# A change to a kernel

A Trainium2 kernel in raw Bass. Each change is traced through the code before it is run; then its result is given, and at the end why.

## The inputs

From the reference program:

~~~python
kernel_name = 'mk_early_fusion_d1_tok_img768_r4_c4f79b'
~~~

The reference program's inputs, by name, type and shape:

~~~text
x: float32 [4, 3, 96, 96]
txt: float32 [4, 512, 192]
L0_tok_curve: int32 [256, 2]
L0_tok_proj_w: float32 [192, 3]
L0_tok_proj_b: float32 [192]
L0_attn_Wq: float32 [192, 768]
L0_attn_Wk: float32 [192, 768]
L0_attn_Wv: float32 [192, 384]
L0_attn_Wg: float32 [192, 384]
L0_attn_Wo: float32 [384, 192]
L0_attn_gn_weight: float32 [384]
L0_attn_gn_bias: float32 [384]
L0_ffn_P: float32 [8, 192, 16]
L0_ffn_C: float32 [8, 64, 16]
L0_ffn_W1: float32 [8, 64, 16, 32]
L0_ffn_b1: float32 [8, 64, 32]
L0_ffn_W2: float32 [8, 64, 32, 16]
L0_ffn_b2: float32 [8, 64, 16]
L0_ffn_G1: float32 [128, 64]
L0_ffn_g1b: float32 [64]
L0_ffn_G2: float32 [64, 192]
L0_ffn_g2b: float32 [192]
~~~

## The kernel

This version passes the check below. Parts that the changes do not touch are left out, as marked.

~~~python
from contextlib import ExitStack
import concourse.bass as bass
from concourse import mybir
F32 = mybir.dt.float32
BF16 = mybir.dt.bfloat16
I32 = mybir.dt.int32
ALU = mybir.AluOpType
ACT = mybir.ActivationFunctionType
AXX = mybir.AxisListType.X
P = 128
B, CIN, IMG = 4, 3, 96
NPATCH, TXT, D = 256, 512, 192
D2 = D - P
T = NPATCH + TXT
CH = T // P
TILES = B * CH
PAIRS = TILES // 2
H, DQK, DV = 6, 128, 64
QK = H * DQK
HV = H * DV
VP = HV // P
S, R, M, TOPK, HID, GH = 8, 16, 64, 4, 32, 64
BLK = 512
NBLK = B * T // BLK
NIT = NBLK * 4
# ... lines 26 to 31 stand in the diff
def ds(start, size):
    return bass.ds(start, size)
def fused_layer(nc, t):
    out = t["out"]
    w1_parts = nc.dram_tensor("w1_parts", (3, P, M * HID), BF16, kind="Internal").ap()
    b1_parts = nc.dram_tensor("b1_parts", (3, P, P), BF16, kind="Internal").ap()
    z_parts = nc.dram_tensor("z_parts", (3, P, B * T), BF16, kind="Internal").ap()
    w_parts = nc.dram_tensor("w_parts", (3, S * M, B * T), BF16, kind="Internal").ap()
    with ExitStack() as ctx:
        def alloc(stack, name, shape, dt=F32):
            return stack.enter_context(nc.sbuf_tensor(name, shape, dt))
        def sb(name, shape, dt=F32):
            return alloc(ctx, name, shape, dt)
        def sem(name):
            return ctx.enter_context(nc.semaphore(name))
        h = sb("h", [P, TILES + 2, D])
        ident = sb("ident", [P, P])
        stats = sb("stats", [P, TILES + 2, 6])
        mean = sb("mean", [P, TILES + 2])
        rstd = sb("rstd", [P, TILES + 2])
        gns = sb("gns", [P, TILES, VP, 6])
        lns = sb("lns", [P, 4, TILES + 2])
        with ExitStack() as region:
# ... lines 55 to 61 stand in the diff
            sc = alloc(region, "sc", [P, S, M + 4])
            mr = alloc(region, "mr", [P, S, M + 4])
            dist = alloc(region, "dist", [P, S * M + S * TOPK])
            taken = alloc(region, "taken", [P, S, M])
            wn = alloc(region, "wn", [P, S, M])
        gap = ctx.enter_context(nc.sbuf_tensor("region_one", [P, 2 * TILES * VP * P], F32))
        with ExitStack() as region:
# ... lines 69 to 74 left out
            t2 = alloc(region, "t2", [P, 4, H, DQK])
            qkT = alloc(region, "qkT", [P, 4, H, P])
            pT = alloc(region, "pT", [P, 2, H, P])
            vn = alloc(region, "vn", [P, 2, H, DV])
            state = alloc(region, "state", [P, 2, H, DV])
# ... lines 80 to 86 stand in the diff
            iota_p = alloc(region, "iota_p", [P, 1])
            iota_x = alloc(region, "iota_x", [P, IMG])
            row_hot = alloc(region, "row_hot", [IMG, NPATCH])
            col_hot = alloc(region, "col_hot", [P, 2, IMG])
# ... lines 91 to 93 left out
        w1st = sb("w1st", [P, S, M * HID], BF16)
        zT = sb("zT", [P, B * T])
        w2cur = sb("w2cur", [P, 8, 4, 32])
        b2w = sb("b2w", [P, 4, P])
        sel = sb("sel", [96, 8, P], BF16)
        cblk = sb("cblk", [P, S * M])
        pw = sb("pw", [P, 2, P])
        g1 = sb("g1", [P, 2, GH])
        g1b = sb("g1b", [GH, 1])
        g2 = sb("g2", [GH + 1, D])
        uT = sb("uT", [GH + 1, BLK])
        wo = sb("wo", [P, VP, D])
        gnw = sb("gnw", [P, VP])
        gnb = sb("gnb", [P, VP])
        halves = sb("halves", [P, P])
        gmv = sb("gmv", [P, B, VP, 2])
# ... lines 110 to 116 stand in the diff
        top8 = sb("top8", [P, S, 8])
        top4 = sb("top4", [P, S, TOPK])
        norm = sb("norm", [P, 2, S])
# ... lines 120 to 133 stand in the diff
            return ps[p0:p1, n * 512 + a:n * 512 + b]
        block = ctx.enter_context(nc.Block())
        names = ("ld_img ld_text ld_attn ld_late ld_w1 ld_scr st_w1 st_z zero hot seen picked_s pix_t pixt_s img image "
                 "st1 ln_var ln_std ln_done xn_d xn_t xn_e "
                 "q0 q1 k0 k1 v0 v1 g0 g1s rq0 rq1 rk0 rk1 ve0 ve1 ge0 ge1 aq0 aq1 ak0 ak1 tq0 tq1 tk0 tk1 "
                 "eq0 eq1 ek0 ek1 sc0 sc1 m0 m1 st0s st1s o0 o1 oe0 oe1 se0 se1 reset dchain "
                 "gn_in gn_m gn_dev gn_v gn_std gn_done yn yg_d wo_s res "
# ... lines 141 to 150 stand in the diff
        def settle(eng):
            eng.wait_ge(s["ready"], 1)
        @block.sync
        def _(sp):
            sp.dma_start(curve_bc[:, :, :], _bcast(t["curve"], IMG)).then_inc(s["ld_img"], 16)
# ... lines 156 to 161 left out
            sp.dma_start(ident[:, :], t["ident"]).then_inc(s["ld_img"], 16)
            for b in range(B):
# ... lines 164 to 188 stand in the diff
                             w1_parts[k].rearrange("(s r) n -> r s n", r=R)).then_inc(s["ld_scr"], 16)
# ... lines 190 to 200 stand in the diff
                    sp.dma_start(w_parts[k, :, ds(tile * P, P)].rearrange("(g p) n -> p g n", p=P),
                                 wp[:, k, :, :]).then_inc(s["w_stored"], 16)
            def load_stack(i, par, blk, a, kt):
                for n, k in enumerate((0, 0, 1, 0, 2, 1)):
                    sp.dma_start(zst[R * n:R * n + R, ds(par, 1), :, :].rearrange("p o j n -> p (o j) n"),
                                 z_parts[k, ds(a * (4 * R), 4 * R), ds(blk * BLK, BLK)]
                                 .rearrange("(j r) n -> r j n", r=R)).then_inc(s["stack"], 16)
                for k in range(3):
                    sp.dma_start(wst[32 * k:32 * k + 32, ds(par, 1), :, :].rearrange("p o j n -> p (o j) n"),
                                 _gate_rows(w_parts, k, a, kt, blk)).then_inc(s["stack"], 16)
            def load_w2(i, combo, half):
# ... lines 212 to 240 stand in the diff
                    sp.wait_ge(s["fin_h"], LENT + blk + 1)
                    for x in range(2):
                        sp.dma_start(out[ds(bb * 2 + x, 1), ds(cb * 2 * P, 2 * P), :]
                                     .rearrange("o (k p) e -> p (o k) e", p=P),
                                     h[:, ds(blk * 4 + x, 3), :][:, 0:3:2, :]).then_inc(s["stored"], 16)
            sp.wait_ge(s["stored"], 16 * 2 * NBLK)
        @block.tensor
        def _(pe):
            pe.wait_ge(s["ld_img"], 16 * 7)
            pe.wait_ge(s["hot"], 1)
            for n in range(2):
                for k in range(3):
                    mm = pe.matmul(bank(3 * n + k, 0, 384), row_hot[:, n * P:n * P + P],
# ... lines 254 to 256 left out
            for n in range(2):
                mm = pe.transpose(bank(6, n * P, n * P + P, 0, B * CIN + 1), pix[:, n, :], ident[:, :])
            mm.then_inc(s["pix_t"], 1)
            pe.wait_ge(s["pixt_s"], 1)
            for n in range(2):
                for k in range(2):
                    mm = pe.matmul(bank(2 * n + k, 0, 384), pixT[:, n, :], wblk[:, 384 * k:384 * k + 384],
                                   start=True, stop=True)
            mm.then_inc(s["img"], 1)
            def xn_turn(n):
                pe.wait_ge(s["xn_d"], n + 1)
                for x in range(2):
                    pe.transpose(bank(4, x * P, x * P + P), xn[:, x, 0:P], ident[:, :])
                    mm = pe.transpose(bank(4, (2 + x) * P, (3 + x) * P, 0, D2), xn[:, x, P:D], ident[:, :])
# ... lines 271 to 274 left out
            def wide(to, x, col, n, name):
                for a in range(0, n, 512):
# ... lines 277 to 279 left out
                    mm = pe.matmul(bank(to + a // 512, 0, w), xnT[0:D2, x, 1, :], wcat[0:D2, 1, col + a:col + a + w],
                                   start=False, stop=True)
                mm.then_inc(s[name], 1)
            def values_gates(to, x):
                wide(to, x, 2 * QK, HV, f"v{x}")
                for g in range(VP):
                    col = 2 * QK + HV + g * P
# ... lines 287 to 360 left out
            pe.matmul(bank(0, 0, 24), halves[:, :], gmv[:, :, :, :].rearrange("p b g k -> p (b g k)"),
                      start=True, stop=True).then_inc(s["gn_m"], 1)
# ... lines 363 to 384 stand in the diff
                pe.wait_ge(s["y_begun"], LENT + tile)
                pe.wait_ge(s["zc"], tile + 1)
                pe.matmul(bank(7), zcur[:, :], cblk[:, :], start=True, stop=True).then_inc(s["s_full"], 1)
            def turn_gates(tile):
                pe.wait_ge(s["p_w"], LENT + tile + 1)
                for g in range(4):
                    mm = pe.transpose(bank(7, g * P, g * P + P),
                                      wn[:, 2 * g:2 * g + 2, :].rearrange("p s m -> p (s m)"), ident[:, :])
# ... lines 393 to 459 stand in the diff
                    mm = pe.matmul(bank(0, 0, 512, 0, GH), g1[:, a, :], ysum[:, ds(i * 2 + a + 1, 1), :]
                                   .rearrange("p o n -> p (o n)"), start=(a == 0), stop=(a == 1))
                mm.then_inc(s["fin_u"], 1)
                pe.wait_ge(s["fin_g"], i + 1)
                pe.wait_ge(s["fin_h"], LENT + i)
                for n in range(4):
                    mm = pe.matmul(bank(1 + n, 0, D), uT[:, n * P:n * P + P], g2[:, :], start=True, stop=True)
# ... lines 467 to 472 stand in the diff
            for n in range(2):
                for k in range(2):
# ... lines 475 to 480 stand in the diff
                act.wait_ge(s["xn_t"], LENT + n + 1)
                act.copy(xnT[:, :, 0, :], bank(4, 0, 2 * P).rearrange("p (x n) -> p x n", x=2))
# ... lines 483 to 488 stand in the diff
                    for x in range(2):
                        act.wait_ge(s["g0" if x == 0 else "g1s"], k + 1)
                        act.activation(gate[:, ds(k * 2 + x, 1), :, :].rearrange("p o g n -> p (o g n)"),
                                       bank(5 + 2 * x, 0, 384), ACT.Silu).then_inc(s[f"ge{x}"], 1)
                    xn_out(k + 1)
                    for x, kind in ((0, 1), (1, 0), (0, 0), (1, 1)):
                        what = "qk"[kind]
                        act.wait_ge(s[f"t{what}{x}"], k + 1)
                        act.wait_ge(s[f"o{x}"], LENT + k)
# ... lines 498 to 540 stand in the diff
                act.wait_ge(s["p_taken"], LENT + tile)
                act.wait_ge(s["p_dist"], LENT + tile)
                act.copy(sc[:, :, 0:M], bank(7).rearrange("p (s m) -> p s m", m=M)).then_inc(s["s_copied"], 1)
            def exps(tile):
                act.wait_ge(s["p_dist"], LENT + tile + 1)
                act.activation(dist[:, :], dist[:, :], ACT.Exp).then_inc(s["e_done"], 1)
            def high_part(tile):
                act.wait_ge(s["t_full"], LENT + tile + 1)
                act.wait_ge(s["w_stored"], LENT + 48 * tile)
                act.copy(wp[:, 0, :, :].rearrange("p g n -> p (g n)"), bank(7)).then_inc(s["hi_done"], 1)
                act.wait_ge(s["b2_full"], LENT + tile)
                act.copy(wT[:, :, :].rearrange("p g n -> p (g n)"), bank(7)).then_inc(s["wT_done"], 1)
            def begin_sums(tile, blk, col):
# ... lines 554 to 572 stand in the diff
                        exps(i + LEAD)
                    if prep and n == 6:
# ... lines 575 to 581 stand in the diff
            with act.Fori(NIT - LEAD, NIT) as i:
                iteration(i, False)
            with act.Fori(0, NBLK) as i:
                act.wait_ge(s["fin_u"], i + 1)
                act.wait_ge(s["fin_o"], LENT + i)
# ... lines 587 to 589 left out
        def _(dve):
            links = [0]
            def link(ins):
                links[0] += 1
                ins.then_inc(s["dchain"], 1)
                dve.wait_ge(s["dchain"], links[0])
            dve.memset(h[:, TILES:TILES + 2, :], 0.0)
            dve.memset(stats[:, TILES:TILES + 2, :], 0.0)
            link(dve.memset(pix[:, :, :], 1.0))
            dve.wait_ge(s["ld_img"], 16 * 7)
            dve.tensor_scalar(row_hot[:, :], curve_bc[:, :, 1], iota_p[0:IMG, 0:1], None, ALU.is_equal).then_inc(s["hot"], 1)
            link(dve.tensor_copy(curve_f[:, :, :], curve_n[:, :, :]))
# ... lines 602 to 607 stand in the diff
                                       ps[:, 3 * n * 512:(3 * n + 3) * 512].rearrange("p (k f) -> p k f", k=3)[:, :, 0:384]
                                       .rearrange("p k (b x) -> p k b x", x=IMG),
                                       _mid2(col_hot[:, n, :], 3, 4), ALU.mult))
                ins = dve.tensor_reduce(pix[:, n, 0:B * CIN], picked.rearrange("p (n x) -> p n x", x=IMG), AXX, ALU.add)
# ... lines 612 to 614 left out
            def moments(n, extra):
# ... lines 616 to 619 left out
                link(dve.tensor_tensor(lns[:, 0, :], lns[:, 1, :], lns[:, 1, :], ALU.mult))
                link(dve.tensor_tensor(lns[:, 1, :], st[:, :, 2], st[:, :, 5], ALU.add))
                link(dve.tensor_scalar(lns[:, 1, :], lns[:, 1, :], 1.0 / D, EPS, ALU.mult, ALU.add))
                dve.scalar_tensor_tensor(lns[:, 2, :], lns[:, 0, :], 0.25, lns[:, 1, :], ALU.mult,
# ... lines 624 to 629 stand in the diff
                dve.bn_stats(stats[:, ds(i, 1), :].rearrange("p o k -> p (o k)"),
                             h[:, ds(i, 1), :].rearrange("p o e -> p (o e)")).then_inc(s["st1"], 1)
            dve.wait_ge(s["st1"], TILES)
            moments(1, 0)
            def xn_make(n):
                dve.wait_ge(s["xn_t"], LENT + n)
                for x in range(2):
                    ins = dve.tensor_scalar(xn[:, x, :], h[:, ds(n * 2 + x, 1), :].rearrange("p o e -> p (o e)"),
# ... lines 638 to 645 left out
            def rotate(x, kind, k, c):
# ... lines 647 to 656 left out
                dve.tensor_tensor(t2[:, n, :, hd:], src[:, :, 0:hd], table(c, 2 * kind + 1, hd, DQK),
                                  ALU.mult).then_inc(s[f"r{what}{x}"], 1)
            def values(x, k, c):
                dve.wait_ge(s[f"v{x}"], k + 1)
# ... lines 661 to 666 stand in the diff
                dve.wait_ge(s["se1"], LENT + bb * CH)
                dve.memset(state[:, :, :, :], 0.0).then_inc(s["reset"], 1)
                with dve.Fori(0, CH) as c:
# ... lines 670 to 692 left out
                    for x in range(2):
                        dve.wait_ge(s[f"oe{x}"], LENT + k + 1)
                        for g in range(VP):
                            ins = dve.bn_stats(gns[:, ds(k * 2 + x, 1), g, :].rearrange("p o k -> p (o k)"),
                                               oT[:, ds(k * 2 + x, 1), g, :].rearrange("p o n -> p (o n)"))
                    ins.then_inc(s["st1"], 1)
            dve.wait_ge(s["st1"], TILES + PAIRS)
            attention_over(dve)
            for b in range(B):
                first = 12 * (b // 2) + b % 2
# ... lines 703 to 711 stand in the diff
            dve.tensor_tensor(gtmp[:, 1, :, :], gtmp[:, 0, :, :], gtmp[:, 0, :, :], ALU.mult).then_inc(s["gn_dev"], 1)
            link(dve.tensor_scalar(gtmp[:, 4, :, :], m1[:, :, :, 1], EPS, None, ALU.add))
            link(dve.tensor_copy(gtmp[:, 5, :, :], m1[:, :, :, 0]))
# ... lines 715 to 765 stand in the diff
                dve.tensor_copy(zcur[:, :], zT[:, ds(tile * P, P)]).then_inc(s["zc"], 1)
            def carry_waits():
                dve.memset(carrier[:, :], 0.0)
            def search(tile):
                dve.wait_ge(s["s_copied"], tile + 1)
                dve.wait_ge(s["p_dist"], LENT + tile)
                dve.wait_ge(s["p_taken"], LENT + tile)
                carry_waits()
                for g in range(S):
                    ins = dve.max(top8[:, g, :], sc[:, g, 0:M])
# ... lines 776 to 782 left out
                for g in range(S):
                    ins = dve.match_replace(mr[:, g, :], top8[:, g, :], sc[:, g, :], TAKEN)
                ins.then_inc(s["t_mr"], 1)
            def normaliser(tile):
                dve.wait_ge(s["e_done"], tile + 1)
                dve.wait_ge(s["p_w"], LENT + tile)
                dve.tensor_reduce(norm[:, 0, :], dist[:, S * M:].rearrange("p (s k) -> p s k", k=TOPK), AXX,
                                  ALU.add).then_inc(s["n_done"], 1)
                dve.wait_ge(s["n_done"], LENT + tile * 3 + 1)
# ... lines 792 to 810 stand in the diff
                dve.wait_ge(s["y_begun"], LENT + begun)
                v = ysum[:, slot, :].rearrange("p o n -> p (o n)")
                dve.tensor_tensor(v, bank(6), v, ALU.add).then_inc(s["y_kept"], 1)
            def iteration(i, prep):
                for n in range(8):
                    for j in range(4):
# ... lines 817 to 834 stand in the diff
            with dve.Fori(NIT - LEAD, NIT) as i:
                iteration(i, False)
            keep_sums(NIT, slice(12, 13), TILES)
            dve.wait_ge(s["y_kept"], LENT + NIT + 1)
            dve.memset(carrier[:, :], 0.0).then_inc(s["fin_y"], NBLK)
# ... lines 840 to 843 left out
                dve.tensor_tensor(v, src, v, ALU.add).then_inc(s["fin_h"], 1)
        @block.gpsimd
        def _(pool):
# ... lines 847 to 857 left out
            def gates(tile):
                pool.wait_ge(s["p_em"], LENT + tile)
                pool.wait_ge(s["n_done"], LENT + tile * 3)
# ... lines 861 to 866 left out
                pool.wait_ge(s["t_mr"], LENT + tile + 1)
                pool.tensor_tensor(taken[:, :, :], sc[:, :, 0:M], mr[:, :, 0:M], ALU.subtract).then_inc(s["p_taken"], 1)
                pool.wait_ge(s["p_taken"], LENT + tile + 1)
                pool.wait_ge(s["e_done"], tile + 1)
                pool.wait_ge(s["t_full"], LENT + tile)
                pool.tensor_tensor(taken[:, :, :], dist[:, 0:S * M].rearrange("p (s m) -> p s m", m=M),
                                   taken[:, :, :], ALU.mult).then_inc(s["p_em"], 1)
# ... lines 874 to 879 stand in the diff
                pool.wait_ge(s["mid_done"], tile + 1)
                pool.tensor_tensor(wp[:, 2, :, :], wr[:, :, :], wp[:, 1, :, :], ALU.subtract).then_inc(s["lo_done"], 1)
            pool.wait_ge(s["ready"], 1)
# ... lines 883 to 895 left out
def constants():
# ... lines 897 to 913 left out
    sel = np.zeros((3, 32, 8, 4, HID))
# ... lines 915 to 930 left out
    cblk = np.zeros((S, R, S, M), f)
# ... lines 932 to 935 left out
    b2 = np.zeros((2, M, 4, 4, 32), f)
    for k in range(S):
        b2[k % 2, :, k // 2, k % 4, 0:R] = g["L0_ffn_b2"][k]
    g1 = np.zeros((4, 32, 2, GH), f)
# ... lines 940 to 964 left out
~~~

## The check

Each version is built for the chip and then run in the instruction-level simulator with its race detector on. The run must end, and the outputs must be finite and agree with the reference within bounds. A version can fail by a data race, a semaphore race, a deadlock, NaN or inf, wrong values, a read of memory that it has not written, or a refusal by the build. The simulator fills memory that was never written with NaN and refuses most reads of bytes that still belong to an earlier tile.

## Change 1, to the kernel above

~~~diff
--- before.py
+++ after.py
@@ -26,6 +26,8 @@
 LEAD = 5
 LENT = 1
 UNITS = 32
+RING = 16
+AHEAD = 6
 TAKEN = -2.0 ** 100
 FILLER = -2.0 ** 101
 EPS = 1e-5
@@ -55,7 +57,6 @@
             oT = alloc(region, "oT", [P, TILES, VP, P])
             gate = alloc(region, "gate", [P, TILES, VP, P])
         with ExitStack() as region:
-            ring = alloc(region, "ring", [P, 8, BLK])
             ysum = alloc(region, "ysum", [P, 13, BLK])
             zst = alloc(region, "zst", [P, 2, 4, BLK], BF16)
             wst = alloc(region, "wst", [P, 2, 4, BLK], BF16)
@@ -80,7 +81,11 @@
             xn = alloc(region, "xn", [P, 2, D])
             xnT = alloc(region, "xnT", [P, 2, 2, P])
             xim = t1[0:IMG, 0:2, :, :].rearrange("p a h d -> p (a h d)")[:, 0:B * CIN * IMG]
-            picked = t2[:, 0:2, :, :].rearrange("p a h d -> p (a h d)")[:, 0:B * CIN * IMG]
+            picked = pT[:, :, :, :].rearrange("p a h d -> p (a h d)")[:, 0:B * CIN * IMG]
+            w1f = t2[:, :, :, :].rearrange("p a h d -> p (a h d)")[:, 0:M * HID]
+            w1p = qkT[:, :, :, :].rearrange("p a h d -> p (a h d)").bitcast(BF16).rearrange("p (k n) -> p k n", k=3)
+            b1f = vn[:, 0, 0:2, :].rearrange("p a h -> p (a h)")
+            b1p = vn[:, 1, :, :].rearrange("p a h -> p (a h)").bitcast(BF16)[:, 0:3 * P].rearrange("p (k n) -> p k n", k=3)
             curve_bc = alloc(region, "curve_bc", [IMG, NPATCH, 2], I32)
             curve_n = alloc(region, "curve_n", [P, 2, 2], I32)
             curve_f = alloc(region, "curve_f", [P, 2, 2])
@@ -110,7 +115,7 @@
         gtmp = sb("gtmp", [P, 6, B, VP])
         gscale = sb("gscale", [P, B, VP])
         gbias = sb("gbias", [P, B, VP])
-        yg = sb("yg", [P, 2, VP, P])
+        yg = sb("yg", [P, 4, VP, P])
         zcur = sb("zcur", [P, P])
         carrier = sb("carrier", [P, 1])
         act_carrier = sb("act_carrier", [P, 1])
@@ -120,14 +125,12 @@
         wp = sb("wp", [P, 3, 4, P], BF16)
         wr = sb("wr", [P, 4, P])
         wT = sb("wT", [P, 4, P])
-        w1f = sb("w1f", [P, M * HID])
-        w1p = sb("w1p", [P, 3, M * HID], BF16)
-        b1f = sb("b1f", [P, P])
-        b1p = sb("b1p", [P, 3, P], BF16)
-        zp = sb("zp", [P, 3, BLK], BF16)
-        zr = sb("zr", [P, BLK])
-        x2 = sb("x2", [P, 4, D])
-        x2T = sb("x2T", [P, 2, BLK])
+        with ExitStack() as region:
+            zp = alloc(region, "zp", [P, 3, BLK], BF16)
+            zr = alloc(region, "zr", [P, BLK])
+            x2 = alloc(region, "x2", [P, 4, D])
+            x2T = alloc(region, "x2T", [P, 2, BLK])
+        ring = sb("ring", [P, RING, BLK])
         del gap
         ps = ctx.enter_context(nc.psum_tensor("ps", [P, 8 * 512], F32))
         def bank(n, a=0, b=512, p0=0, p1=P):
@@ -141,10 +144,10 @@
                  "x2_d x2_t x2_e z_s z_hi z_r z_mid z_lo b_hi b_r b_mid "
                  "a_full a_free w_full w_free w2_done y_done y_kept zc s_full s_copied t_top t_mr p_dist p_taken e_done "
                  "n_done p_em p_w t_full hi_done r_done mid_done lo_done w_stored stack w2_lo w2_hi wT_done b2_full y_begun sel_cast "
-                 "ready fin_y fin_u fin_g fin_o fin_h stored").split()
+                 "ready cleared w1_lo fin_y fin_u fin_g fin_o fin_h stored").split()
         s = {n: sem(n) for n in names}
         lent = ("oe0 se0 oe1 se1 m0 m1 o0 o1 aq0 aq1 ak0 ak1 x2_e x2_t z_s res wo_s y_begun "
-                "t_mr p_dist p_taken b2_full w_stored st_z fin_o fin_h s_full p_w lo_done t_full p_em n_done w2_done y_kept w_full xn_t").split()
+                "t_mr p_dist p_taken b2_full w_stored st_z fin_o fin_h s_full p_w lo_done t_full p_em n_done w2_done y_kept w_full xn_t z_r z_lo").split()
         def attention_over(eng):
             for n in ("oe0", "oe1", "se0", "se1", "ge0", "ge1", "xn_e"):
                 eng.wait_ge(s[n], PAIRS + (n == "xn_e") + LENT * (n in lent))
@@ -164,25 +167,25 @@
                 first = 12 * (b // 2) + 4 + b % 2
                 sp.dma_start(h[:, first:first + 7:2, :],
                              t["txt"][b].rearrange("(c p) e -> p c e", p=P)).then_inc(s["ld_text"], 16)
+            sp.dma_start(w1f, t["w1"]).then_inc(s["ld_w1"], 16)
+            sp.dma_start(b1f, t["b1"]).then_inc(s["ld_w1"], 16)
             sp.dma_start(wcat[:, 0, :], t["wcat"][0:P, :]).then_inc(s["ld_attn"], 16)
             sp.dma_start(wcat[0:D2, 1, :], t["wcat"][P:D, :]).then_inc(s["ld_attn"], 16)
             sp.dma_start(rope[:, :, :, :], t["rope"]).then_inc(s["ld_attn"], 16)
             sp.dma_start(oscale[:, :, :, :], t["oscale"]).then_inc(s["ld_attn"], 16)
             sp.dma_start(vscale[:, :, :], t["vscale"]).then_inc(s["ld_attn"], 16)
             sp.dma_start(causal[:, :], t["causal"]).then_inc(s["ld_attn"], 16)
+            sp.wait_ge(s["w1_lo"], 1)
+            for k in range(3):
+                sp.dma_start(w1_parts[k], w1p[:, k, :]).then_inc(s["st_w1"], 16)
+                sp.dma_start(b1_parts[k], b1p[:, k, :]).then_inc(s["st_w1"], 16)
             attention_over(sp)
-            sp.dma_start(w1f[:, :], t["w1"]).then_inc(s["ld_w1"], 16)
-            sp.dma_start(b1f[:, :], t["b1"]).then_inc(s["ld_w1"], 16)
             for dst, src in ((halves[:, :], t["halves"]), (gnw[:, :], t["gnw"]), (gnb[:, :], t["gnb"]),
                              (wo[:, :, :], t["wo"].rearrange("(c p) e -> p c e", p=P)),
                              (pw[:, 0, :], t["pw"][0:P, :]), (pw[0:D2, 1, :], t["pw"][P:D, :]),
-                             (cblk[:, :], t["cblk"]), (b2w[:, :, :], t["b2"]), (x2T[0:96, :, :], t["sel"]), (g1[:, :, :], t["g1"]),
-                             (g1b[:, :], t["g1b"]), (g2[:, :], t["g2"])):
+                             (cblk[:, :], t["cblk"]), (b2w[:, :, :], t["b2"]), (x2T[0:96, :, :], t["sel"]),
+                             (g1[:, :, :], t["g1"]), (g1b[:, :], t["g1b"]), (g2[:, :], t["g2"])):
                 sp.dma_start(dst, src).then_inc(s["ld_late"], 16)
-            sp.wait_ge(s["z_lo"], 1)
-            for k in range(3):
-                sp.dma_start(w1_parts[k], w1p[:, k, :]).then_inc(s["st_w1"], 16)
-                sp.dma_start(b1_parts[k], b1p[:, k, :]).then_inc(s["st_w1"], 16)
             sp.wait_ge(s["st_w1"], 96)
             for n, k in enumerate((0, 1, 0, 2, 0, 1)):
                 sp.dma_start(w1st[R * n:R * n + R, :, :],
@@ -190,11 +193,10 @@
             for k in range(3):
                 sp.dma_start(w1st[96 + k:97 + k, :, :],
                              b1_parts[k].rearrange("(o s a) n -> o s (a n)", o=1, s=S)).then_inc(s["ld_scr"], 16)
-            with sp.Fori(0, NBLK) as i:
-                sp.wait_ge(s["z_lo"], i + 2)
+            def store_z(i):
+                sp.wait_ge(s["z_lo"], LENT + i + 1)
                 sp.dma_start(z_parts[:, :, ds(i * BLK, BLK)].rearrange("k p n -> p k n"),
                              zp[:, :, :]).then_inc(s["st_z"], 16)
-            sp.wait_ge(s["st_z"], LENT + 16 * NBLK)
             def store_gates(tile):
                 sp.wait_ge(s["lo_done"], LENT + tile + 1)
                 for k in range(3):
@@ -212,29 +214,33 @@
                 sp.dma_start(w2cur[:, 4 * half:4 * half + 4, :, :].rearrange("p q j r -> p (q j r)"),
                              t["w2"][ds(combo, 1), :, 512 * half:512 * half + 512]
                              .rearrange("o p n -> (o p) n")).then_inc(s["w2_hi" if half else "w2_lo"], 16)
+            store_z(0)
             with sp.Fori(0, LEAD) as i:
+                store_z(i + 1)
                 store_gates(i)
+            sp.wait_ge(s["st_z"], LENT + 16 * NBLK)
             sp.wait_ge(s["w_stored"], LENT + 48 * LEAD)
-            sp.wait_ge(s["ready"], 1)
+            sp.wait_ge(s["cleared"], 1)
             load_stack(0, 0, 0, 0, 0)
             load_w2(0, 0, 0)
-            def step(i, last=False, gates=True):
+            def step(i, gates, last=False):
                 sp.wait_ge(s["w2_done"], LENT + 8 * i + 1)
                 load_w2(i, i % 4, 1)
-                if not last:
-                    sp.wait_ge(s["w_full"], LENT + UNITS * i)
-                    sp.wait_ge(s["stack"], 144 * (i + 1))
-                    sp.wait_ge(s["w_stored"], LENT + (48 * (i + LEAD) if gates else 48 * TILES))
-                    n = i + 1
-                    load_stack(n, n % 2, n // 4, (n // 2) % 2, n % 2)
-                    sp.wait_ge(s["w2_done"], LENT + 8 * i + 5)
-                    load_w2(n, n % 4, 0)
+                if last:
+                    return
+                sp.wait_ge(s["w_full"], LENT + UNITS * i)
+                sp.wait_ge(s["stack"], 144 * (i + 1))
+                sp.wait_ge(s["w_stored"], LENT + gates)
+                n = i + 1
+                load_stack(n, n % 2, n // 4, (n // 2) % 2, n % 2)
+                sp.wait_ge(s["w2_done"], LENT + 8 * i + 5)
+                load_w2(n, n % 4, 0)
             with sp.Fori(0, NIT - LEAD) as i:
-                step(i)
+                step(i, 48 * (i + LEAD))
                 store_gates(i + LEAD)
             with sp.Fori(NIT - LEAD, NIT - 1) as i:
-                step(i, gates=False)
-            step(NIT - 1, last=True)
+                step(i, 48 * TILES)
+            step(NIT - 1, 48 * TILES, last=True)
             with sp.Fori(0, 2) as bb:
                 with sp.Fori(0, 3) as cb:
                     blk = bb * 3 + cb
@@ -363,22 +369,23 @@
             pe.wait_ge(s["gn_dev"], 1)
             pe.matmul(bank(1, 0, 12), halves[:, :], gtmp[:, 1, :, :].rearrange("p b g -> p (b g)"),
                       start=True, stop=True).then_inc(s["gn_v"], 1)
-            with pe.Fori(0, PAIRS) as k:
-                for x in range(2):
-                    pe.wait_ge(s["yg_d"], k * 2 + x + 1)
-                    pe.wait_ge(s["res"], LENT + k * 2)
+            with pe.Fori(0, NBLK) as k:
+                for x in range(4):
+                    pe.wait_ge(s["yg_d"], k * 4 + x + 1)
+                    pe.wait_ge(s["res"], LENT + k * 4)
                     for g in range(VP):
                         mm = pe.matmul(bank(2 + x, 0, D), yg[:, x, g, :], wo[:, g, :], start=(g == 0), stop=(g == VP - 1))
                     mm.then_inc(s["wo_s"], 1)
-            with pe.Fori(0, NBLK) as i:
+            def turn_x2(i):
                 pe.wait_ge(s["x2_d"], i + 1)
                 pe.wait_ge(s["x2_e"], LENT + i)
                 for n in range(4):
                     pe.transpose(bank(4, n * P, n * P + P), x2[:, n, 0:P], ident[:, :])
                     mm = pe.transpose(bank(5, n * P, n * P + P, 0, D2), x2[:, n, P:D], ident[:, :])
                 mm.then_inc(s["x2_t"], 1)
+            def project_z(i):
                 pe.wait_ge(s["x2_e"], LENT + i + 1)
-                pe.wait_ge(s["z_r"], i + 1)
+                pe.wait_ge(s["z_r"], LENT + i)
                 pe.matmul(bank(6), pw[:, 0, :], x2T[:, 0, :], start=True, stop=False)
                 pe.matmul(bank(6), pw[0:D2, 1, :], x2T[0:D2, 1, :], start=False, stop=True).then_inc(s["z_s"], 1)
             def scores(tile):
@@ -393,67 +400,78 @@
                 mm.then_inc(s["t_full"], 1)
             def gated_b2(tile):
                 pe.wait_ge(s["wT_done"], tile + 1)
-                pe.wait_ge(s["r_done"], tile + 1)
                 for a in range(2):
                     for g in range(2):
                         mm = pe.matmul(bank(7, a * P, a * P + P), b2w[:, 2 * a + g, :], wT[:, 2 * a + g, :],
                                        start=(g == 0), stop=(g == 1))
                 mm.then_inc(s["b2_full"], 1)
-            pe.wait_ge(s["z_r"], NBLK + 1)
+            turn_x2(0)
+            project_z(0)
             with pe.Fori(0, LEAD) as i:
+                turn_x2(i + 1)
                 scores(i)
+                project_z(i + 1)
                 turn_gates(i)
                 gated_b2(i)
-            pe.wait_ge(s["ready"], 1)
+            pe.wait_ge(s["cleared"], 1)
+            pe.wait_ge(s["z_r"], LENT + NBLK)
             pe.wait_ge(s["sel_cast"], 1)
-            pe.matmul(bank(6), sel[0:96, 0, :], zst[0:96, 1, 0, :], start=True, stop=True)
+            pe.matmul(bank(6), ring[:, RING - 1, 0:P], ring[:, RING - 1, :], start=True, stop=True)
             pe.wait_ge(s["ld_scr"], 16 * 9)
-            def second(n, i, u0, wait):
+            w1flat = w1st[:, :, :].rearrange("p s n -> p (s n)")
+            zflat = zst[:, :, :, :].rearrange("p a j n -> p (a j n)")
+            wflat = wst[:, :, :, :].rearrange("p a j n -> p (a j n)")
+            def first(i, u):
+                m = i + 1 if u >= UNITS else i
+                v = u % UNITS
+                n, j = v // 4, v % 4
+                if v == 0:
+                    pe.wait_ge(s["stack"], 144 * (m + 1))
+                pe.wait_ge(s["a_free"], UNITS * i + u + 1)
+                base = ((m // 2) % 2) * (4 * M * HID) + (m % 2) * (32 * HID)
+                pe.matmul(bank(v % 4), w1flat[0:99, ds(base + (j * (M * HID) + n * P), P)],
+                          zflat[0:99, ds((m % 2) * (4 * BLK) + j * BLK, BLK)],
+                          start=True, stop=True).then_inc(s["a_full"], 1)
+            def second(n, wait):
                 pe.wait_ge(s["w_free"], wait + 2)
                 for j in range(4):
-                    mm = pe.matmul(bank(6, 0, 512, 32 * j, 32 * j + 32), w2cur[:, n, j, :], ring[:, (4 * n + j) % 8, :],
+                    mm = pe.matmul(bank(6, 0, 512, 32 * j, 32 * j + 32), w2cur[:, n, j, :], ring[:, (4 * n + j) % RING, :],
                                    start=(n == 0), stop=(n == 7), skip_group_check=True)
                 mm.then_inc(s["w2_done"], 1)
                 return mm
-            def iteration(i, prep):
-                par = i % 2
-                a = (i // 2) % 2
-                base = a * (4 * M * HID) + par * (32 * HID)
-                pe.wait_ge(s["stack"], 144 * (i + 1))
-                w1flat = w1st[:, :, :].rearrange("p s n -> p (s n)")
-                zflat = zst[:, :, :, :].rearrange("p a j n -> p (a j n)")
-                wflat = wst[:, :, :, :].rearrange("p a j n -> p (a j n)")
+            def iteration(i, prep, last=False):
                 for n in range(8):
                     for j in range(4):
                         u = 4 * n + j
-                        pe.wait_ge(s["a_free"], UNITS * i + u + 1)
-                        pe.matmul(bank(u % 4), w1flat[0:99, ds(base + j * (M * HID) + n * P, P)],
-                                  zflat[0:99, ds(par * (4 * BLK) + j * BLK, BLK)],
-                                  start=True, stop=True).then_inc(s["a_full"], 1)
                         pe.wait_ge(s["w_free"], UNITS * i + u + 1)
                         pe.matmul(bank(4 + u % 2), sel[:, n, :],
-                                  wflat[0:96, ds(par * (4 * BLK) + j * BLK, BLK)],
+                                  wflat[0:96, ds((i % 2) * (4 * BLK) + j * BLK, BLK)],
                                   start=True, stop=True).then_inc(s["w_full"], 1)
+                        if not last or u + AHEAD < UNITS:
+                            first(i, u + AHEAD)
                     if n == 0:
-                        second(7, i, 28, UNITS * i)
+                        second(7, UNITS * i)
                     else:
                         if n == 1:
                             pe.wait_ge(s["y_kept"], LENT + i + 1)
                             pe.wait_ge(s["w2_lo"], 16 * (i + 1))
                         if n == 5:
                             pe.wait_ge(s["w2_hi"], 16 * (i + 1))
-                        second(n - 1, i, 4 * (n - 1), UNITS * i + 4 * n)
-                    if prep and n == 1:
+                        second(n - 1, UNITS * i + 4 * n)
+                    if prep and n == 0:
                         scores(i + LEAD)
+                    if prep and n == 5:
+                        turn_gates(i + LEAD)
                     if prep and n == 6:
-                        turn_gates(i + LEAD)
-                    if prep and n == 7:
                         gated_b2(i + LEAD)
+            for u in range(AHEAD):
+                first(0, u)
             with pe.Fori(0, NIT - LEAD) as i:
                 iteration(i, True)
-            with pe.Fori(NIT - LEAD, NIT) as i:
+            with pe.Fori(NIT - LEAD, NIT - 1) as i:
                 iteration(i, False)
-            second(7, NIT, 28, UNITS * NIT)
+            iteration(NIT - 1, False, last=True)
+            second(7, UNITS * NIT)
             with pe.Fori(0, NBLK) as i:
                 pe.wait_ge(s["fin_y"], i + 1)
                 for a in range(2):
@@ -467,6 +485,9 @@
                 mm.then_inc(s["fin_o"], 1)
         @block.scalar
         def _(act):
+            act.wait_ge(s["ld_w1"], 32)
+            act.copy(w1p[:, 0, :], w1f)
+            act.copy(b1p[:, 0, :], b1f).then_inc(s["b_hi"], 1)
             act.wait_ge(s["pix_t"], 1)
             act.copy(pixT[:, :, :], bank(6, 0, 2 * P, 0, B * CIN + 1).rearrange("p (n t) -> p n t", n=2)).then_inc(s["pixt_s"], 1)
             act.wait_ge(s["img"], 1)
@@ -475,6 +496,9 @@
                     mm = act.copy(h[:, 12 * k + 2 * n:12 * k + 2 * n + 2, :],
                                   bank(2 * n + k, 0, 384).rearrange("p (b e) -> p b e", b=2))
             mm.then_inc(s["image"], 1)
+            act.wait_ge(s["b_r"], 1)
+            act.copy(w1p[:, 1, :], w1f)
+            act.copy(b1p[:, 1, :], b1f).then_inc(s["b_mid"], 1)
             act.wait_ge(s["ln_var"], 1)
             act.activation(lns[:, 3, :], lns[:, 2, :], ACT.Sqrt).then_inc(s["ln_std"], 1)
             def xn_out(n):
@@ -483,6 +507,7 @@
                 act.copy(xnT[0:D2, :, 1, :], bank(4, 2 * P, 4 * P, 0, D2)
                          .rearrange("p (x n) -> p x n", x=2)).then_inc(s["xn_e"], 1)
             xn_out(0)
+            act.wait_ge(s["st_w1"], 96)
             with act.Fori(0, 2) as bb:
                 with act.Fori(0, CH) as c:
                     k = bb * CH + c
@@ -498,43 +523,39 @@
                         to = (0 if x else 4) + 2 * kind
                         act.copy(qkT[:, 2 * x + kind, :, :].rearrange("p h n -> p (h n)"),
                                  ps[:, to * 512:to * 512 + QK]).then_inc(s[f"e{what}{x}"], 1)
-            act.wait_ge(s["ld_w1"], 32)
-            act.copy(w1p[:, 0, :], w1f[:, :])
-            act.copy(b1p[:, 0, :], b1f[:, :]).then_inc(s["b_hi"], 1)
-            act.wait_ge(s["b_r"], 1)
-            act.copy(w1p[:, 1, :], w1f[:, :])
-            act.copy(b1p[:, 1, :], b1f[:, :]).then_inc(s["b_mid"], 1)
             act.wait_ge(s["gn_std"], 1)
             act.activation(gtmp[:, 3, :, :], gtmp[:, 2, :, :], ACT.Sqrt).then_inc(s["gn_std"], 1)
             act.wait_ge(s["ld_late"], 16 * 12)
             act.copy(sel[:, :, :].rearrange("p q n -> p (q n)"), x2T[0:96, :, :].rearrange("p a n -> p (a n)")).then_inc(s["sel_cast"], 1)
             act.wait_ge(s["gn_done"], 1)
             with act.Fori(0, 2) as bb:
-                with act.Fori(0, CH) as c:
-                    k = bb * CH + c
-                    for x in range(2):
-                        act.wait_ge(s["wo_s"], LENT + k * 2)
+                with act.Fori(0, CH // 2) as cb:
+                    k = bb * (CH // 2) + cb
+                    for x in range(4):
+                        act.wait_ge(s["wo_s"], LENT + k * 4)
                         for g in range(VP):
-                            col = (bb * 2 + x) * VP + g
+                            col = (bb * 2 + x % 2) * VP + g
                             mm = act.activation(yg[:, x, g, :],
-                                                oT[:, ds(k * 2 + x, 1), g, :].rearrange("p o n -> p (o n)"),
+                                                oT[:, ds(k * 4 + x, 1), g, :].rearrange("p o n -> p (o n)"),
                                                 ACT.Identity,
                                                 bias=gbias[:, :, :].rearrange("p b g -> p (b g)")[:, ds(col, 1)],
                                                 scale=gscale[:, :, :].rearrange("p b g -> p (b g)")[:, ds(col, 1)])
                         mm.then_inc(s["yn"], 1)
             act.wait_ge(s["ln_var"], 2)
             act.activation(lns[:, 3, :], lns[:, 2, :], ACT.Sqrt).then_inc(s["ln_std"], 1)
-            with act.Fori(0, NBLK) as i:
+            act.wait_ge(s["sel_cast"], 1)
+            def x2_out(i):
                 act.wait_ge(s["x2_t"], LENT + i + 1)
-                act.wait_ge(s["sel_cast"], 1)
                 act.wait_ge(s["z_s"], LENT + i)
                 act.copy(x2T[:, 0, :], bank(4))
                 act.copy(x2T[0:D2, 1, :], bank(5, 0, 512, 0, D2)).then_inc(s["x2_e"], 1)
+            def z_out(i):
                 act.wait_ge(s["z_s"], LENT + i + 1)
                 act.wait_ge(s["st_z"], LENT + 16 * i)
                 act.copy(zT[:, ds(i * BLK, BLK)], bank(6))
                 act.copy(zp[:, 0, :], bank(6)).then_inc(s["z_hi"], 1)
-                act.wait_ge(s["z_r"], i + 2)
+            def z_mid(i):
+                act.wait_ge(s["z_r"], LENT + i + 1)
                 act.copy(zp[:, 1, :], zr[:, :]).then_inc(s["z_mid"], 1)
             def copy_scores(tile):
                 act.wait_ge(s["s_full"], LENT + tile + 1)
@@ -554,19 +575,24 @@
                 act.wait_ge(s["b2_full"], LENT + tile + 1)
                 act.copy(ysum[:, ds(blk * 2 + 1, 2), ds(col, P)],
                          bank(7, 0, 2 * P).rearrange("p (a n) -> p a n", a=2)).then_inc(s["y_begun"], 1)
+            x2_out(0)
+            z_out(0)
+            z_mid(0)
             act.wait_ge(s["ready"], 1)
             with act.Fori(0, LEAD) as i:
+                x2_out(i + 1)
                 copy_scores(i)
+                z_out(i + 1)
                 exps(i)
+                z_mid(i + 1)
                 high_part(i)
                 begin_sums(i, i // 4, (i % 4) * P)
             def iteration(i, prep):
                 for n in range(8):
-                    act.wait_ge(s["w2_done"], LENT + 8 * i + n)
                     for j in range(4):
                         u = 4 * n + j
                         act.wait_ge(s["a_full"], UNITS * i + u + 1)
-                        act.activation(ring[:, u % 8, :], bank(u % 4), ACT.Gelu_apprx_tanh).then_inc(s["a_free"], 1)
+                        act.activation(ring[:, u % RING, :], bank(u % 4), ACT.Gelu_apprx_tanh).then_inc(s["a_free"], 1)
                     if prep and n == 1:
                         copy_scores(i + LEAD)
                     if prep and n == 4:
@@ -575,7 +601,7 @@
                         high_part(i + LEAD)
                     if prep and n == 7:
                         begin_sums(i + LEAD, (i + LEAD) // 4, ((i + LEAD) % 4) * P)
-            act.wait_ge(s["ready"], 1)
+            act.wait_ge(s["cleared"], 1)
             act.copy(act_carrier[:, :], ident[:, 0:1]).then_inc(s["a_free"], 4)
             with act.Fori(0, NIT - LEAD) as i:
                 iteration(i, True)
@@ -602,6 +628,9 @@
             for n in range(2):
                 ins = dve.tensor_scalar(col_hot[:, n, :], iota_x[:, :], curve_f[:, n, 0:1], None, ALU.is_equal)
             link(ins)
+            dve.wait_ge(s["b_hi"], 1)
+            dve.tensor_tensor(w1f, w1f, w1p[:, 0, :], ALU.subtract)
+            dve.tensor_tensor(b1f, b1f, b1p[:, 0, :], ALU.subtract).then_inc(s["b_r"], 1)
             dve.wait_ge(s["seen"], 1)
             for n in range(2):
                 link(dve.tensor_tensor(picked.rearrange("p (k b x) -> p k b x", k=3, x=IMG),
@@ -624,6 +653,10 @@
                                          ALU.add).then_inc(s["ln_var"], 1)
                 dve.wait_ge(s["ln_std"], n)
                 link(dve.reciprocal(rstd[:, :], lns[:, 3, :]))
+            dve.wait_ge(s["b_mid"], 1)
+            dve.wait_ge(s["b_r"], 1)
+            dve.tensor_tensor(w1p[:, 2, :], w1f, w1p[:, 1, :], ALU.subtract)
+            dve.tensor_tensor(b1p[:, 2, :], b1f, b1p[:, 1, :], ALU.subtract).then_inc(s["w1_lo"], 1)
             dve.wait_ge(s["image"], 1)
             dve.wait_ge(s["ld_text"], 64)
             with dve.Fori(0, TILES) as i:
@@ -661,6 +694,8 @@
                 dve.tensor_tensor(vn[:, x, :, :], bank(4 + 2 * x, 0, HV).rearrange("p (h v) -> p h v", v=DV),
                                   _last(vscale[:, ds(c, 1), :].rearrange("p o h -> p (o h)"), DV),
                                   ALU.mult).then_inc(s[f"ve{x}"], 1)
+            dve.wait_ge(s["w1_lo"], 1)
+            dve.wait_ge(s["st_w1"], 96)
             with dve.Fori(0, 2) as bb:
                 dve.wait_ge(s["o0"], LENT + bb * CH)
                 dve.wait_ge(s["o1"], LENT + bb * CH)
@@ -703,9 +738,6 @@
                 for g in range(VP):
                     ins = dve.bn_aggr(gmv[:, b, g, :], gns[:, first:first + 11:2, g, :])
             ins.then_inc(s["gn_in"], 1)
-            dve.wait_ge(s["b_hi"], 1)
-            dve.tensor_tensor(w1f[:, :], w1f[:, :], w1p[:, 0, :], ALU.subtract)
-            dve.tensor_tensor(b1f[:, :], b1f[:, :], b1p[:, 0, :], ALU.subtract).then_inc(s["b_r"], 1)
             dve.wait_ge(s["gn_m"], 1)
             m1 = bank(0, 0, 24).rearrange("p (b g k) -> p b g k", b=B, g=VP)
             link(dve.tensor_tensor(gtmp[:, 0, :, :], gmv[:, :, :, 0], m1[:, :, :, 0], ALU.subtract))
@@ -715,51 +747,50 @@
             dve.wait_ge(s["gn_v"], 1)
             dve.tensor_tensor(gtmp[:, 2, :, :], bank(1, 0, 12).rearrange("p (b g) -> p b g", b=B), gtmp[:, 4, :, :],
                               ALU.add).then_inc(s["gn_std"], 1)
-            dve.wait_ge(s["b_mid"], 1)
-            dve.tensor_tensor(w1p[:, 2, :], w1f[:, :], w1p[:, 1, :], ALU.subtract)
-            dve.tensor_tensor(b1p[:, 2, :], b1f[:, :], b1p[:, 1, :], ALU.subtract).then_inc(s["z_lo"], 1)
             dve.wait_ge(s["gn_std"], 2)
             dve.wait_ge(s["ld_late"], 16 * 12)
             link(dve.reciprocal(gtmp[:, 0, :, :], gtmp[:, 3, :, :]))
             link(dve.tensor_tensor(gscale[:, :, :], gtmp[:, 0, :, :], _mid(gnw[:, :], B), ALU.mult))
             link(dve.tensor_tensor(gtmp[:, 4, :, :], gtmp[:, 5, :, :], gscale[:, :, :], ALU.mult))
             dve.tensor_tensor(gbias[:, :, :], _mid(gnb[:, :], B), gtmp[:, 4, :, :], ALU.subtract).then_inc(s["gn_done"], 1)
-            with dve.Fori(0, PAIRS) as k:
-                for x in range(2):
-                    dve.wait_ge(s["yn"], k * 2 + x + 1)
+            with dve.Fori(0, NBLK) as k:
+                for x in range(4):
+                    dve.wait_ge(s["yn"], k * 4 + x + 1)
                     v = yg[:, x, :, :].rearrange("p g n -> p (g n)")
-                    dve.tensor_tensor(v, v, gate[:, ds(k * 2 + x, 1), :, :].rearrange("p o g n -> p (o g n)"),
+                    dve.tensor_tensor(v, v, gate[:, ds(k * 4 + x, 1), :, :].rearrange("p o g n -> p (o g n)"),
                                       ALU.mult).then_inc(s["yg_d"], 1)
-                for x in range(2):
-                    hx = h[:, ds(k * 2 + x, 1), :].rearrange("p o e -> p (o e)")
-                    dve.wait_ge(s["wo_s"], LENT + k * 2 + x + 1)
+                for x in range(4):
+                    dve.wait_ge(s["wo_s"], LENT + k * 4 + x + 1)
+                    hx = h[:, ds(k * 4 + x, 1), :].rearrange("p o e -> p (o e)")
                     dve.tensor_tensor(hx, bank(2 + x, 0, D), hx, ALU.add).then_inc(s["res"], 1)
-                    dve.wait_ge(s["res"], LENT + k * 2 + x + 1)
-                    dve.bn_stats(stats[:, ds(k * 2 + x, 1), :].rearrange("p o k -> p (o k)"), hx).then_inc(s["st1"], 1)
-            dve.wait_ge(s["st1"], TILES + PAIRS + TILES)
+                dve.wait_ge(s["res"], LENT + k * 4 + 4)
+                for x in range(4):
+                    ins = dve.bn_stats(stats[:, ds(k * 4 + x, 1), :].rearrange("p o k -> p (o k)"),
+                                       h[:, ds(k * 4 + x, 1), :].rearrange("p o e -> p (o e)"))
+                ins.then_inc(s["st1"], 1)
+            dve.wait_ge(s["st1"], TILES + PAIRS + NBLK)
             dve.wait_ge(s["dchain"], links[0])
             moments(2, 0)
             dve.wait_ge(s["yg_d"], TILES)
-            dve.memset(ring[:, :, :], 0.0)
-            dve.memset(ysum[:, :, :], 0.0)
-            dve.memset(zst[:, :, :, :], 0.0)
-            dve.memset(wst[:, :, :, :], 0.0)
-            dve.memset(w2cur[:, :, :, :], 0.0)
+            dve.memset(ysum[:, 0, :], 0.0)
+            dve.memset(zst[96:99, :, :, :], 1.0)
+            dve.memset(w2cur[:, 7, :, :], 0.0)
             dve.memset(uT[:, :], 1.0)
-            link(dve.memset(norm[:, :, :], 0.0))
-            link(dve.memset(zst[96:99, :, :, :], 1.0))
-            dve.memset(sc[:, :, M:M + 4], FILLER).then_inc(s["z_r"], 1)
-            with dve.Fori(0, NBLK) as i:
+            dve.memset(sc[:, :, M:M + 4], FILLER).then_inc(s["ready"], 1)
+            def x2_make(i):
                 dve.wait_ge(s["x2_t"], LENT + i)
                 for n in range(4):
                     ins = dve.tensor_scalar(x2[:, n, :], h[:, ds(i * 4 + n, 1), :].rearrange("p o e -> p (o e)"),
                                             mean[:, ds(i * 4 + n, 1)], rstd[:, ds(i * 4 + n, 1)],
                                             ALU.subtract, ALU.mult)
                 ins.then_inc(s["x2_d"], 1)
+            def z_rest(i):
                 dve.wait_ge(s["z_hi"], i + 1)
+                dve.wait_ge(s["z_lo"], LENT + i)
                 dve.tensor_tensor(zr[:, :], bank(6), zp[:, 0, :], ALU.subtract).then_inc(s["z_r"], 1)
+            def z_low(i):
                 dve.wait_ge(s["z_mid"], i + 1)
-                dve.wait_ge(s["z_r"], i + 2)
+                dve.wait_ge(s["z_r"], LENT + i + 1)
                 dve.tensor_tensor(zp[:, 2, :], zr[:, :], zp[:, 1, :], ALU.subtract).then_inc(s["z_lo"], 1)
             def place_z(tile):
                 dve.wait_ge(s["s_full"], LENT + tile)
@@ -792,19 +823,19 @@
                 dve.tensor_scalar(norm[:, 0, :], norm[:, 0, :], -TAKEN, None, ALU.mult).then_inc(s["n_done"], 1)
                 dve.wait_ge(s["n_done"], LENT + tile * 3 + 2)
                 dve.reciprocal(norm[:, 1, :], norm[:, 0, :]).then_inc(s["n_done"], 1)
-            def remainder(tile):
-                dve.wait_ge(s["wT_done"], tile + 1)
-                dve.wait_ge(s["lo_done"], LENT + tile)
-                dve.tensor_tensor(wr[:, :, :].rearrange("p g n -> p (g n)"), bank(7),
-                                  wp[:, 0, :, :].rearrange("p g n -> p (g n)"), ALU.subtract).then_inc(s["r_done"], 1)
-            dve.wait_ge(s["z_r"], NBLK + 1)
-            dve.memset(carrier[:, :], 0.0).then_inc(s["ready"], 1)
+            x2_make(0)
+            z_rest(0)
+            z_low(0)
             dve.wait_ge(s["ready"], 1)
             with dve.Fori(0, LEAD) as i:
+                x2_make(i + 1)
                 place_z(i)
+                z_rest(i + 1)
                 search(i)
+                z_low(i + 1)
                 normaliser(i)
-                remainder(i)
+            dve.wait_ge(s["st_z"], LENT + 16 * NBLK)
+            dve.memset(ring[:, RING - 4:RING, :], 0.0).then_inc(s["cleared"], 1)
             def keep_sums(i, slot, begun):
                 dve.wait_ge(s["w2_done"], LENT + 8 * i + 1)
                 dve.wait_ge(s["y_kept"], LENT + i)
@@ -817,18 +848,16 @@
                         u = 4 * n + j
                         dve.wait_ge(s["a_free"], UNITS * i + u + 1 + 4)
                         dve.wait_ge(s["w_full"], LENT + UNITS * i + u + 1)
-                        dve.tensor_tensor(ring[:, u % 8, :], bank(4 + u % 2), ring[:, u % 8, :],
+                        dve.tensor_tensor(ring[:, u % RING, :], bank(4 + u % 2), ring[:, u % RING, :],
                                           ALU.mult).then_inc(s["w_free"], 1)
+                        if prep and u == 0:
+                            place_z(i + LEAD)
                     if n == 0:
-                        if prep:
-                            place_z(i + LEAD)
                         keep_sums(i, ds((i + 1) // 2, 1), i + LEAD - 1 if prep else TILES)
                     if prep and n == 2:
                         search(i + LEAD)
-                    if prep and n == 5:
+                    if prep and n == 4:
                         normaliser(i + LEAD)
-                    if prep and n == 6:
-                        remainder(i + LEAD)
             dve.memset(carrier[:, :], 0.0).then_inc(s["w_free"], 2)
             with dve.Fori(0, NIT - LEAD) as i:
                 iteration(i, True)
@@ -874,6 +903,8 @@
                 pool.wait_ge(s["p_em"], LENT + tile + 1)
                 pool.wait_ge(s["n_done"], LENT + tile * 3 + 3)
                 pool.tensor_tensor(wn[:, :, :], taken[:, :, :], _last(norm[:, 1, :], M), ALU.mult).then_inc(s["p_w"], 1)
+                pool.wait_ge(s["wT_done"], tile + 1)
+                pool.tensor_tensor(wr[:, :, :], wT[:, :, :], wp[:, 0, :, :], ALU.subtract).then_inc(s["r_done"], 1)
                 settle(pool)
                 pool.wait_ge(s["r_done"], tile + 1)
                 pool.tensor_copy(wp[:, 1, :, :], wr[:, :, :]).then_inc(s["mid_done"], 1)
~~~

### Trace

1. Hunks in order.
- RING = 16, AHEAD = 6.
- `ring` leaves the oT/gate overlay.
- `picked` moves to pT. w1f, w1p, b1f and b1p become views of t2, qkT and vn.
- `yg` goes to 4 slots.
- zp, zr, x2 and x2T become a released region under the new 16-slot `ring`.
- Semaphores `cleared` and `w1_lo` appear; z_r and z_lo become lent.
- sync: w1 load and store come early; `store_z`, `step` reshaped.
- tensor: wo loop by 4 (banks 2-5), z work interleaved with the LEAD tiles, `first` six units ahead, `r_done` wait gone.
- scalar: w1 split early, z interleaved, `w2_done` wait gone.
- vector: the same moves, most memsets dropped, `remainder` gone.
- gpsimd: computes wr from wT.

2. Space. S = 8, R = 16. Up to the overlay: h 19968, ident 512, stats 640, mean and rstd 256, gns 1728, lns 416, in all 23520. The gap adds 73728, giving 97248. From w1st (32768) and zT (12288) through norm the sum reaches 167488, with yg at 6144. wp, wr and wT bring 174656, and ring 32768 brings 207424. The Trainium skill gives about 208 KiB usable, 212992, so it fits. The overlay now needs 53632 of 73728 bytes.

3. View sizes. t2 holds 3072 floats, and w1f needs 2048. qkT holds 3072 floats, or 6144 bf16, exactly 3 x 2048. vn[:,0,0:2] is 128 floats; vn[:,1] is 384 floats, or 768 bf16, and 384 are used. pT holds 1536, and `picked` needs 1152. All fit.

4. w1 chain. ACT waits ld_w1 32 and writes part 0 (b_hi). DVE subtracts in place (b_r). ACT writes part 1 (b_mid). DVE waits b_mid and b_r and writes part 2 (w1_lo). sync stores six DMAs, st_w1 = 96. Can this cycle? ACT's b_hi comes before its `pix_t` wait, and DVE's b_hi wait precedes pix. ACT needs b_r only after the image copies, while DVE waits b_mid only after producing pix. No cycle.
Is reuse ordered? ACT waits st_w1 96 before writing qkT; DVE waits w1_lo and st_w1 96 before rotate and vn. Those waits cover the views. The writer of pT stands in omitted lines; the printed reduction of `picked` feeds pix, on which the whole later image chain depends.

5. wo loop. k runs 0..5, tile = 4k + x, and with k = 3bb + cb the batch is 2bb + x%2, matching `col`. ACT rewrites yg after wo_s LENT + 4k; PE rewrites banks 2-5 after res LENT + 4k. bn_stats waits res LENT + 4k + 4. st1 gains 6, matching `TILES + PAIRS + NBLK`.

6. z pipeline, i = 0 then 1. `project_z(1)` waits z_r LENT+1, after DVE has read bank 6, itself after z_hi, so ACT has read it too. `z_out(1)` waits st_z LENT+16, so zp is free. `z_rest(1)` waits z_lo LENT+1, and z_lo follows z_mid, so zr is free. `x2_out(1)` waits z_s LENT+1, so x2T is free. place_z(4) reads block 1, whose zT was copied before z_hi 2, already waited for.
Order across queues: z_low(1) needs z_mid(1), which needs exps(0), which needs p_dist from the search that DVE issued before z_low. store_z(i+1) precedes store_gates(i), and z_lo(i+1) precedes the normaliser. No cycle. NBLK = 6 = LEAD + 1, so every block is made.

7. Ring over zp, zr, x2, x2T: those take 12288 bytes, ring slots 0-5. ACT's first ring write waits `cleared`. DVE sets that after st_z LENT + 96, and ACT has itself waited z_s for the last block, so PE's x2T reads are finished. Slots 12-15 start 24576 bytes in, beyond the region.

8. Dropped memsets. Who writes first? zst rows 0-95 and wst rows 0-95 come from load_stack (6 x 16 and 3 x 32), and zst 96-98 from the memset of 1. norm is written by tensor_reduce and reciprocal. ysum slots 1-12 come from begin_sums, and slot 0 is zeroed. The first `second(7, 0)` reads ring 12-15 (zeroed before `cleared`) and w2cur 7 (zeroed). The priming matmul reads ring 15 and writes zero over bank 6 after z_r LENT+6 with start=True, so second(7)'s start=False adds to defined zeros.

9. ACT no longer waits w2_done. Can it overwrite ring slot u%16 before `second` reads it? Group g (units 4g..4g+3) is read by second(g), issued after w unit 4g+7, hence after first(4g+13). The next owner of the slot is unit 4g+16, whose first is issued later. MATMULs complete in program order by the Trainium skill's TensorE page, so a_full for unit 4g+16 implies second(g) finished. second(g) itself waited w_free through unit 4g+3, covering DVE's multiply. For g = 7 the next use is unit 44 = 12 of the next trip, also after. Closed by order.

10. Look-ahead. first(u) waits a_free u+1 with 4 lent, meaning activation u-4 is done, so bank u%4 is free. At u = 27, first(33) waits activation 29. ACT meets high_part after unit 27, which needs t_full issued at n = 5; then units 28 and 29 have a_full already. gated_b2 follows and gets wT_done. begin_sums after unit 31 gets b2_full.
turn_gates at n = 5 needs p_w: exps follows unit 19, the normaliser follows DVE unit 19, and PE has already issued firsts to 29 and w to 23. No cycle.
At u = 26, stack 144(i+2) is waited; step(i) loads it after w2_done 8i+1 and w_full 32i, both early. w_full 32i also implies every first of trip i-1 completed, so the zst and wst parity is free. The last trip stops at u+6 < 32, and counts end at 768.

11. Weight halves. load_w2 half 1 of i waits LENT+8i+1, the prior second(7); half 0 of i+1 waits 8i+5, second(3). PE's w2_lo and w2_hi waits remain.

12. gpsimd remainder. It reads wT and wp, both SBUF, so the PSUM ban is met. Could PE write bank 7 too early without r_done? DVE no longer reads bank 7; ACT's second read signals wT_done, which PE waits. Could wT be overwritten while gpsimd reads it? ACT's next high_part needs t_full, which needs p_w of the next tile, issued after gpsimd's r_done wait. wr reuse: the wT_done of tile+1 follows w_stored 48(tile+1), which follows lo_done. wr's next reader waits r_done. Ordered across the eight cores as well.

13. store_gates and w_parts. Block b's first load is at i = 4b-1, with w_stored 48(i+5), so tiles through 4b+3 have landed. store_gates(i+5) follows step(i). Consistent.

14. Weighing. No printed line leaves an access unordered, and counts and slots agree. The riskiest new access is ACT's ring write without w2_done, closed by PE order through a_full. Some risk remains in omitted attention lines around pT and t2. The forecast is a pass.

Verdict before the run: it passes the check (chance of passing: 77 in 100).

### Result

The version passed the check.

## Why change 1 passed

A near version deadlocked:

~~~text
DeadlockException: Deadlock detected!
simulate(): machine quiescent with 6 timeline(s) still parked — deadlock:
  The program has branches, so an instruction said to be still to come may never run.
  Core 0: PE is stuck at I-3948 (FusedRegOps, just before kernel.py:431): a_free (Sem187) is 772 and must be >= 773. Everything found on this core that adds to it has run; ACT I-2607 (Activation, kernel.py:592) is the last in program order.
  Core 0: SP is stuck at I-3867 (FusedRegOps, just before kernel.py:248): fin_h (Sem224) is 1 and must be >= 2. DVE I-3701 (TensorTensor, kernel.py:870) would add 1, but comes 11 instructions after I-3684, where DVE is stuck.
[cut]
~~~

From that version to this one:

~~~diff
--- before.py
+++ after.py
@@ -224,11 +224,13 @@
             load_stack(0, 0, 0, 0, 0)
             load_w2(0, 0, 0)
-            def step(i, gates):
+            def step(i, gates, last=False):
                 sp.wait_ge(s["w2_done"], LENT + 8 * i + 1)
                 load_w2(i, i % 4, 1)
+                if last:
+                    return
                 sp.wait_ge(s["w_full"], LENT + UNITS * i)
                 sp.wait_ge(s["stack"], 144 * (i + 1))
                 sp.wait_ge(s["w_stored"], LENT + gates)
-                n = (i + 1) % NIT
+                n = i + 1
                 load_stack(n, n % 2, n // 4, (n // 2) % 2, n % 2)
                 sp.wait_ge(s["w2_done"], LENT + 8 * i + 5)
@@ -237,8 +239,7 @@
                 step(i, 48 * (i + LEAD))
                 store_gates(i + LEAD)
-            with sp.Fori(NIT - LEAD, NIT) as i:
+            with sp.Fori(NIT - LEAD, NIT - 1) as i:
                 step(i, 48 * TILES)
-            sp.wait_ge(s["stack"], 144 * (NIT + 1))
-            sp.wait_ge(s["w2_lo"], 16 * (NIT + 1))
+            step(NIT - 1, 48 * TILES, last=True)
             with sp.Fori(0, 2) as bb:
                 with sp.Fori(0, 3) as cb:
@@ -439,5 +440,5 @@
                 mm.then_inc(s["w2_done"], 1)
                 return mm
-            def iteration(i, prep):
+            def iteration(i, prep, last=False):
                 for n in range(8):
                     for j in range(4):
@@ -447,5 +448,6 @@
                                   wflat[0:96, ds((i % 2) * (4 * BLK) + j * BLK, BLK)],
                                   start=True, stop=True).then_inc(s["w_full"], 1)
-                        first(i, u + AHEAD)
+                        if not last or u + AHEAD < UNITS:
+                            first(i, u + AHEAD)
                     if n == 0:
                         second(7, UNITS * i)
@@ -467,6 +469,7 @@
             with pe.Fori(0, NIT - LEAD) as i:
                 iteration(i, True)
-            with pe.Fori(NIT - LEAD, NIT) as i:
+            with pe.Fori(NIT - LEAD, NIT - 1) as i:
                 iteration(i, False)
+            iteration(NIT - 1, False, last=True)
             second(7, UNITS * NIT)
             with pe.Fori(0, NBLK) as i:
~~~

The place most exposed is the end of the look-ahead. `first(i, u + AHEAD)` waits for `UNITS * i + u + 1` on `a_free`, with u already advanced by 6. ACT supplies the 4 from `act_carrier` plus one per activation: NIT = 24, 24 x 32 = 768, in all 772.

In the passing version the last trip is `iteration(NIT - 1, False, last=True)`, and `if not last or u + AHEAD < UNITS` stops `first` at unit 31. Its largest wait is 736 + 32 = 768.

The near version called `first(i, u + AHEAD)` without a condition on every trip. In trip 23, units 32 to 35 ask for 769 to 772 and pass. Unit 36, issued after w unit 30, asks for 773. The message shows this: `a_free (Sem187) is 772 and must be >= 773`, with every adder run. PE therefore never issues w unit 31. DVE probably parks on `w_full`; its wait is cut from the message. SP's wait on `fin_h` is likely downstream, since DVE's add comes after its stuck instruction.

The deciding rule comes from the code and the message: a wait above the total of all increments never ends. `ring` reuse without ACT's `w2_done` wait rests on program order of MATMULs, as the Trainium skill states. The simulator pass does not establish that on a chip.

The trace in hindsight. Step 10 decided it: "The last trip stops at u+6 < 32, and counts end at 768" is the bound that the near version lacked, though it gets one sentence while the closing step ranks the `ring` write as riskiest. The recounts hold: 207424 bytes against about 208 KiB, overlay 53632, released region 12288, unit 44 for slot reuse after `second(7)`, and activation 29 for `first(33)`. Step 4 rested partly on left-out lines for the writer of pT, and step 14 kept attention lines around pT and t2 open; the pass settles that the simulator met no fault there.

To carry over. When a producer is moved ahead of its loop, compute the last trip's largest semaphore wait and compare it with the sum of all increments, initial credits included; guard the final trip if the wait exceeds it.
